# A change to a kernel

A Trainium2 kernel in raw Bass. Each change is traced through the code before it is run; then its result is given, and at the end why.

## The inputs

The reference program's inputs, by name, type and shape:

~~~text
L0_attn_x: float32 [16, 512, 128]
L0_attn_W_in: float32 [128, 512]
L0_attn_W_xp: float32 [256, 129]
L0_attn_W_B: float32 [64, 256]
L0_attn_W_C: float32 [64, 256]
L0_attn_W_out: float32 [256, 128]
L0_attn_D: float32 [256]
L0_attn_A_log: float32 []
L0_ffn_Wg: float32 [8, 128]
L0_ffn_ln_scale: float32 [8, 128]
L0_ffn_ln_bias: float32 [8, 128]
L0_ffn_W1: float32 [8, 128, 32]
L0_ffn_b1: float32 [8, 32]
L0_ffn_W2: float32 [8, 32, 128]
L0_ffn_b2: float32 [8, 128]
L1_attn_Wq: float32 [1024, 128]
L1_attn_Wk: float32 [1024, 128]
L1_attn_Wv: float32 [128, 128]
L1_attn_Wdl: float32 [192, 128]
L1_attn_Wdt: float32 [16, 128]
L1_attn_Wout: float32 [128, 128]
L1_attn_A_log: float32 [16]
L1_attn_dt_bias: float32 [16]
L1_attn_Lp: float32 [16, 12]
L1_attn_ln_g: float32 [128]
L1_attn_ln_b: float32 [128]
L1_ffn_wf: float32 [128, 128]
L1_ffn_uf: float32 [128, 128]
L1_ffn_bf: float32 [128]
L1_ffn_wi: float32 [128, 128]
L1_ffn_ui: float32 [128, 128]
L1_ffn_bi: float32 [128]
L1_ffn_wc: float32 [128, 128]
L1_ffn_uc: float32 [128, 128]
L1_ffn_bc: float32 [128]
L1_ffn_wo: float32 [128, 128]
L1_ffn_uo: float32 [128, 128]
L1_ffn_bo: float32 [128]
L1_ffn_in_c: float32 [128]
~~~

## The kernel

This version passes the check below. Parts that the changes do not touch are left out, as marked.

~~~python
import numpy as np
B, T, D = 16, 512, 128
TILES = T // 128
INNER, STATE = 256, 64
E, HID = 8, 32
H, HS, HD = 16, 64, 8
LEVELS = 10
CHUNK = 32
NODES = 32
EPS = 1e-5
BIG = 1e30
def _weight_columns():
    return {
        "Win": 2 * INNER, "wdelta": 2, "Dskip": 2, "A0": 1, "WgT": 32, "W1": E * HID,
        "lns": E, "lnb": E, "b1": 2, "Wout0": 2 * D, "W2": 2 * D, "b2": D,
        "Wvdw": 128 + 160 + 16 + 128, "dtb": H, "A1": H, "lng": D, "lnbias": D,
        "WoutT": D, "gates_c": 3 * D, "gate_b": 3, "uo": D, "bo": D, "c0": 1,
        "WinT": 2 * D, "WxpT": INNER, "WBC": INNER, "Lp": 160, "Wq": H * D // 2, "Wk": H * D // 2,
        "gates_x": 3 * D,
    }
def _const_columns():
    return {
        "ident": 128, "sel6": 128, "sel7": 128, "sel_last": 128, "left": 128, "right": NODES,
        "diag": CHUNK, "own_chunk": 4, "own_head": 4, "sum_heads": CHUNK,
        "alpha_mask": 4 * TILES, "beta_mask": TILES * 5, "rank": E, "expert": E * HID, "b2_part": 3,
    }
def _offsets(columns):
    at, out = 0, {}
    for name, width in columns.items():
        out[name] = (at, width)
        at += width
    return out, at
def build(nc, x, weights, consts, out):
# ... lines 34 to 40 left out
    with ExitStack() as ctx:
        def sb(name, cols, dt=fp32, rows=128):
            return ctx.enter_context(nc.sbuf_tensor(name, [rows, cols], dt))
# ... lines 44 to 50 left out
        def w(name, a=0, b=None, rows=128):
            at, width = wat[name]
            t = W if at < kept else gx
            at -= 0 if at < kept else kept
            return t[0:rows, at + a:at + (width if b is None else b)]
        def k(name, a=0, b=None, rows=128):
            at, width = cat[name]
            return K[0:rows, at + a:at + (width if b is None else b)]
        def tile(t, n, width=128):
            return t[:, n * width:(n + 1) * width]
# ... lines 61 to 64 left out
        Gh = sb("Gh", H * 128, fp32r)
        Gl = sb("Gl", H * 128, fp32r)
        GT = sb("GT", H * 128)
# ... lines 68 to 71 left out
        neg_a1 = sb("neg_a1", H)
# ... lines 73 to 92 left out
        ohT = lgT
        lv = sb("lv", 4 * 128 + 64)
        am = lv[0:32, :]
        mask_b = sb("mask_b", T, bf16, 32)
        oh_b = sb("oh_b", T, bf16, 32)
        x1 = sb("x1", T)
        st1 = sb("st1", TILES * 6)
        mv1 = sb("mv1", TILES * 2)
        sm1 = sb("sm1", 2 * TILES)
        st2 = sb("st2", TILES * 6)
        mv2 = sb("mv2", TILES * 2)
        sm2 = sb("sm2", 2 * TILES)
        skip = sb("skip", T)
        xn1 = sb("xn1", T)
        x1T = sb("x1T", T)
        VDW = 432
        vdw = sb("vdw", TILES * VDW)
        lam = sb("lam", TILES * 160)
        x1Th = sb("x1Th", T, fp32r)
        x1Tl = sb("x1Tl", T, fp32r)
        cgt = sb("cgt", 64)
# ... lines 114 to 120 stand in the diff
        lam_own = sb("lam_own", 64 * 6)
        member = sb("member", NODES)
        left_t = sb("left_t", 128)
        rbit = sb("rbit", 5)
        ones_to = sb("ones_to", 6)
        own_coef = sb("own_coef", 6)
        vp = sb("vp", 2048)
        vbd = sb("vbd", TILES * 512)
        rs = sb("rs", 2048)
        ms = sb("ms", 2048)
        nodes = ms
        yt, ytT, ob = rs[:, 0:T], rs[:, T:2 * T], skip
        tf, ti, tg = ms[:, 0:T], ms[:, T:2 * T], rs[:, 3 * T:4 * T]
        ym = sb("ym", 2 * 512)
        dts = pair[:, 0:10 * 64]
        lvs = sb("lvs", 128)
        cell = sb("cell", T)
        hx_dram = nc.dram_tensor("hx_scratch", (B, 128, T), fp32, kind="Internal").ap()
        res_dram = nc.dram_tensor("res_scratch", (B, 128, T), fp32, kind="Internal").ap()
        res = sb("res", T)
        WQ, WK = w("Wq"), w("Wk")
# ... lines 142 to 145 left out
        end_res = free[7:14] + [tile(vp, n, T) for n in range(4)] + [tile(gx, n, T) for n in range(5, 9)] + [res[:, :]]
        c_out = sp0
        P0 = [psum(f"p0_{n}") for n in range(3)]
        P1 = [psum(f"p1_{n}") for n in range(5)]
        names = """loaded heads_loaded folded basis setup_ps setup_ev setup_done G_ps G_ready Gh_ready Gl_ready
# ... lines 151 to 158 left out
            lev_diff lev_neg e4_ready alpha_steps beta_ready vp_ready r_ps r_copied m_ps m_copied
            gx_ps gx_copied cgrow_ready diff_ready diff_abs decay_ready own_steps lamx_ready nodes_ready nodesT_ready
# ... lines 161 to 164 left out
        R = {n: sem(n) for n in names}
        def later(i, n=0):
            return not (isinstance(i, int) and i == 0 and n == 0)
        def view(ap, spec, **sizes):
            return ap.rearrange(spec, **sizes)
        def spread(ap, shape):
            return ap.broadcast_to(shape)
# ... lines 172 to 183 left out
        def _(sp):
# ... lines 185 to 224 left out
            def after():
# ... lines 226 to 233 left out
                sp.wait_ge(R["r_ps"], 4 * B)
# ... lines 235 to 243 left out
        def _(pe):
            def before():
                pe.wait_ge(R["loaded"], 48)
                for n, half in enumerate(("B", "C")):
                    rows = slice(64 * n, 64 * n + 64)
                    for q in range(2):
                        mm = pe.matmul(P0[n][:, 256 * q:256 * q + 256],
                                       w("WxpT", 128 * q, 128 * q + 128)[rows, :], w("WBC")[rows, :],
                                       start=True, stop=True)
                mm.then_inc(R["setup_ps"], 1)
                for e in range(E):
                    mm = pe.matmul(P1[0][32 * (e % 4):32 * (e % 4) + 32, e // 4:e // 4 + 1],
                                   w("W1", HID * e, HID * e + HID), w("lnb", e, e + 1), start=True, stop=True)
                mm.then_inc(R["setup_ps"], 1)
                for q in range(2):
                    mm = pe.matmul(P1[1][:, 0:128], w("WinT", 128 * q, 128 * q + 128),
                                   spread(w("wdelta", q, q + 1), [128, 128]), start=(q == 0), stop=(q == 1))
                mm.then_inc(R["setup_ps"], 1)
                pe.wait_ge(R["setup_ev"], 2)
                for n in range(2):
                    for q in range(2):
                        mm = pe.matmul(P1[2][:, 256 * n:256 * n + 256], w("WinT", 128 * q, 128 * q + 128),
                                       tile(xi, n, 512)[:, 256 * q:256 * q + 256], start=(q == 0), stop=(q == 1))
                mm.then_inc(R["setup_ps"], 1)
                pe.wait_ge(R["setup_done"], 3)
            def fold_heads(a, b):
                pe.wait_ge(R["heads_loaded"], 16)
                for m in range(a, b):
# ... lines 272 to 274 left out
                    for a in range(4):
                        h = 4 * g + a
                        rows, cols = slice(HS * (h // 8), HS * (h // 8) + HS), slice(D * (h % 8), D * (h % 8) + D)
                        mm = pe.matmul(P1[m % 5][:, 128 * a:128 * a + 128], lhs[rows, cols], rhs[rows, cols],
                                       start=True, stop=True)
                    mm.then_inc(R["G_ps"], 1)
            def turn_x(j):
# ... lines 282 to 286 left out
                for n in range(TILES):
                    mm = pe.transpose(tile(P0[0], n), tile(xn, n), ident)
                mm.then_inc(R["xnT_ps"], 1)
# ... lines 290 to 294 left out
                for n in range(TILES):
                    mm = pe.transpose(tile(P0[1], n), tile(xh, n), ident)
                mm.then_inc(R["xhT_ps"], 1)
# ... lines 298 to 305 left out
            def project(j, bank, free, value, lhs, done):
                pe.wait_ge(R[free], value)
                pe.matmul(P0[bank][:, :], lhs, xnT[:, :], start=True, stop=True).then_inc(R[done], 1)
# ... lines 309 to 334 left out
            def out0(j):
# ... lines 336 to 338 left out
                for n in range(TILES):
                    o, t = tile(P0[2], n), slice(128 * n, 128 * n + 128)
# ... lines 341 to 344 left out
                    mm = pe.matmul(o, oh_b[0:24, t], b2_b[0:24, :], start=False, stop=True)
                mm.then_inc(R["out0_ps"], 1)
            def turn_x1(j):
# ... lines 348 to 352 left out
                for n in range(TILES):
                    mm = pe.transpose(tile(P1[0], n), tile(xn1, n), ident)
                mm.then_inc(R["x1T_ps"], 1)
            def values(j):
                pe.wait_ge(R["x1T_ready"], j + 1)
                for n, free in enumerate(("dlam_ready", "ym_ready", "yt_ready", "x1Th_ready")):
# ... lines 359 to 366 left out
            def heads(i, a, b):
                for h in range(a, b):
                    if h < 4:
                        pe.wait_ge(R["vdw_ready"], 4 * i + h + 1)
                    else:
                        pe.wait_ge(R["gx_copied"], 16 * i + h - 2)
                    if h == 0:
                        pe.wait_ge(R["x1Tl_ready"], i + 1)
                        if not later(i):
                            pe.wait_ge(R["Gl_ready"], 1)
                    pe.matmul(head_bank(h)[:, :], tile(Gl, h), x1Th[:, :], start=True, stop=False)
                    pe.matmul(head_bank(h)[:, :], tile(Gh, h), x1Tl[:, :], start=False, stop=False)
                    pe.matmul(head_bank(h)[:, :], tile(Gh, h), x1Th[:, :], start=False, stop=True).then_inc(R["gx_ps"], 1)
            def running_sums(i):
                pe.wait_ge(R["g_ready"], i + 1)
                g = dts[:, 576:640]
                pe.matmul(P1[2][:, 0:64], upto[:, :], g, start=True, stop=False)
                for n in range(1, TILES):
                    mm = pe.matmul(P1[2][:, H * n:64], spread(ones[:, 0:1], [128, 128]), g[:, 0:64 - H * n],
                                   start=False, stop=(n == TILES - 1))
                mm.then_inc(R["cgT_ps"], 1)
            def left_ends(i):
                pe.wait_ge(R["cgt_ready"], i + 1)
                pe.matmul(P1[2][:, 64:128], k("sel6"), cgt[:, :], start=True, stop=True)
                pe.matmul(P1[2][:, 128:192], k("sel7"), cgt[:, :], start=True, stop=True)
                pe.matmul(P1[2][:, 192:224], k("sel_last"),
                          view(cgt[:, :], "p (a b h) -> p a b h", a=2, b=2)[:, :, 0, :], start=True, stop=True)
                pe.matmul(P1[2][:, 224:240], k("sel_last"), cgt[:, 16:32], start=True, stop=True)\
# ... lines 395 to 413 stand in the diff
                    pe.wait_ge(R["G_ready"], 8)
                for g in range(4):
                    if g == 3:
                        pe.wait_ge(R["m_copied"], 4 * i + 1)
                    bank = P1[(4, 0, 3, 4)[g]]
                    for a in range(4):
                        h = 4 * g + a
                        mm = pe.matmul(bank[:, 120 * a:120 * a + 120], tile(GT, h),
                                       view(rs[:, 0:1920], "p (n c) -> p n c", c=128)[:, :, HD * h:HD * h + HD],
                                       start=True, stop=True)
                    mm.then_inc(R["m_ps"], 1)
            def pair_scores(i, n):
                if n == 0:
                    if later(i):
                        pe.wait_ge(R["ob_ready"], i)
                    pe.wait_ge(R["gx_copied"], 16 * i + 16)
                else:
                    pe.wait_ge(R["w_ready"], 4 * i + n)
                for c in range(4):
                    mm = pe.matmul(P1[1][32 * c:32 * c + 32, :], x1T[:, 128 * n + 32 * c:128 * n + 32 * c + 32],
                                   view(gx[:, :], "p (h t) -> p h t", h=H)[:, :, 128 * n + 32 * c:128 * n + 32 * c + 32],
                                   start=True, stop=True)
                mm.then_inc(R["s_ps"], 1)
            def pair_levels(i, n):
                if n == 0:
                    pe.wait_ge(R["lev_diff"], i + 1)
                    pe.wait_ge(R["nodesT_ready"], i + 1)
                else:
                    pe.wait_ge(R["dlam_ready"], 4 * i + n)
                pe.matmul(P1[2][:, :], k("left"), tile(nodesT, n, 512), start=True, stop=True).then_inc(R["lam_ps"], 1)
            def levels(i, n):
                pe.wait_ge(R["m_copied"], 4 * i + 4)
                if n > 0:
                    pe.wait_ge(R["lev_ready"], 4 * i + n)
                node = lambda a: tile(ms, a)
# ... lines 449 to 456 stand in the diff
            def chunk_values(i, n):
                if n > 0:
                    pe.wait_ge(R["ym_ready"], 4 * i + n)
                pe.wait_ge(R["m_copied"], 4 * i + 4)
                pe.wait_ge(R["w_ready"], 4 * i + n + 1)
                pe.wait_ge(R["vbd_ready"], i + 1)
                for g in range(4):
                    at = 512 * n + 128 * g
                    mm = pe.matmul(tile(P1[3], g), pair[:, at:at + 128], vbd[:, at:at + 128], start=True, stop=True)
                mm.then_inc(R["y1_ps"], 1)
            def chunk_sums(i, n):
                if n > 0:
                    pe.wait_ge(R["yt_ready"], 4 * i + n)
                pe.wait_ge(R["ym_ready"], 4 * i + n + 1)
                for c in range(4):
                    mm = pe.matmul(P1[4][32 * c:32 * c + 32, 0:128], k("sum_heads"),
                                   view(tile(ym, n % 2, 512), "p (g c v) -> p g c v", g=4, c=4)[:, :, c, :],
                                   start=True, stop=True)
                mm.then_inc(R["y2_ps"], 1)
            def turn_out(i):
                pe.wait_ge(R["w_ready"], 4 * i + 4)
                pe.wait_ge(R["yt_ready"], 4 * i + 4)
                for n in range(TILES):
                    mm = pe.transpose(tile(P1[1], n), tile(yt, n), ident)
                mm.then_inc(R["ytT_ps"], 1)
            def project_out(i):
                pe.wait_ge(R["ytT_ready"], i + 1)
                for n in range(TILES):
                    mm = pe.matmul(tile(P1[1], n), tile(ytT, n), w("WoutT"), start=True, stop=True)
                mm.then_inc(R["wo_ps"], 1)
# ... lines 487 to 498 left out
            def stages(i, j):
# ... lines 500 to 526 left out
                if i is not None:
                    heads(i, 14, H)
# ... lines 529 to 587 left out
            def cell_out():
                pe.wait_ge(R["c_ready"], B)
                pe.wait_ge(R["tf_ready"], B)
                for n in range(TILES):
                    mm = pe.matmul(tile(P0[0], n), tile(cell, n), w("uo"), start=True, stop=True)
                mm.then_inc(R["cp_ps"], 1)
            schedule(pe, stages, before, lambda: None)
        @block.scalar
        def _(act):
# ... lines 597 to 600 left out
            def before():
# ... lines 602 to 607 left out
                for n in range(2):
                    cp = act.activation(tile(xi, n, 512), P0[n][:, :], ACT.Copy)
                cp.then_inc(R["setup_ev"], 1)
                act.wait_ge(R["setup_ps"], 3)
                act.activation(Mdelta[:, :], P1[1][:, 0:128], ACT.Copy).then_inc(R["setup_ev"], 1)
                act.wait_ge(R["setup_ps"], 4)
                act.activation(MB[:, :], P1[2][:, 0:256], ACT.Copy).then_inc(R["setup_ev"], 1)
                act.activation(MC[:, :], P1[2][:, 256:512], ACT.Copy).then_inc(R["setup_ev"], 1)
# ... lines 616 to 618 left out
            def fold_heads(a, b):
                if a == 0:
                    act.wait_ge(R["heads_loaded"], 16)
                    act.activation(gates_xh[:, :], w("gates_x"), ACT.Copy).then_inc(R["gates_xh_ready"], 1)
                for m in range(a, b):
                    act.wait_ge(R["G_ps"], m + 1)
                    act.activation(tile((pair, GT)[m % 2], m // 2, 512), P1[m % 5][:, :], ACT.Copy, scale=HS ** -0.5)\
                        .then_inc(R["G_ready"], 1)
                if b == 8:
                    act.wait_ge(R["G_ready"], 8)
                    act.activation(Gh[:, :], pair[:, :], ACT.Copy).then_inc(R["Gh_ready"], 1)
# ... lines 630 to 639 left out
            def turned(j):
# ... lines 641 to 643 left out
                act.activation(xnT[:, :], P0[0][:, :], ACT.Copy).then_inc(R["xnT_ready"], 1)
# ... lines 645 to 647 left out
                act.activation(xhT[:, :], P0[1][:, :], ACT.Copy).then_inc(R["xhT_ready"], 1)
# ... lines 649 to 660 left out
            def xi_copy(j):
                if later(j):
                    act.wait_ge(R["yd1_ready"], j)
                for q, bank in ((0, 1), (1, 2)):
                    act.wait_ge(R[f"xi{q}_ps"], j + 1)
                    act.activation(tile(xi, q, T), P0[bank][:, :], ACT.Copy).then_inc(R[f"xi{q}_ready"], 1)
            def gates0(j):
                for q, bank in ((0, 1), (1, 2)):
# ... lines 669 to 671 left out
                    act.activation(tile(th, q, T), P0[bank][:, :], ACT.Tanh, scale=0.5).then_inc(R[f"th{q}_ready"], 1)
# ... lines 673 to 686 left out
            def turned1(i):
# ... lines 688 to 690 left out
                act.activation(x1T[:, :], P1[0][:, :], ACT.Copy).then_inc(R["x1T_ready"], 1)
            def high_part(i):
# ... lines 693 to 695 left out
                act.activation(x1Th[:, :], P1[0][:, :], ACT.Copy).then_inc(R["x1Th_ready"], 1)
            def values(i):
                if later(i):
                    act.wait_ge(R["vbd_ready"], i)
                if later(i):
                    act.wait_ge(R["vp_ready"], i)
                if later(i):
                    act.wait_ge(R["hx_stored"], 16 * i)
                for n in range(TILES):
                    act.wait_ge(R["vdw_ps"], 4 * i + n + 1)
                    act.activation(tile(vdw, n, VDW), P1[(2 + n) % 5][:, 0:VDW], ACT.Copy)\
                        .then_inc(R["vdw_ready"], 1)
            def heads(i, a, b):
                for h in range(a, b):
# ... lines 710 to 713 left out
                    act.activation(tile(gx, h, T), head_bank(h)[:, :], ACT.Copy).then_inc(R["gx_copied"], 1)
# ... lines 715 to 721 left out
            def lam_logs(i):
                if later(i):
                    act.wait_ge(R["nodes_ready"], i)
                if later(i):
                    act.wait_ge(R["alpha_steps"], 2 * i)
                act.wait_ge(R["vdw_ready"], 4 * i + 4)
                act.activation(view(lam[:, :], "p (k c) -> p k c", k=TILES),
                               view(vdw[:, :], "p (k c) -> p k c", k=TILES)[:, :, 128:288], ACT.Abs)\
                    .then_inc(R["lam_steps"], 1)
                act.wait_ge(R["lam_steps"], 3 * i + 1)
                act.activation(lam[:, :], lam[:, :], ACT.Exp, scale=-1.0).then_inc(R["lam_steps"], 1)
                act.wait_ge(R["lam_steps"], 3 * i + 2)
                act.activation(lam[:, :], lam[:, :], ACT.Ln, bias=1.0).then_inc(R["lam_steps"], 1)
            def own_values(i):
                if later(i):
                    act.wait_ge(R["y1_ps"], 4 * i)
                else:
                    act.wait_ge(R["vbd_zero"], 1)
                for c in range(4):
                    p = slice(32 * c, 32 * c + 32)
                    cp = act.activation(view(vbd[p, :], "p (n g c v) -> p n g c v", n=TILES, g=4, c=4)[:, :, :, c],
                                        view(view(vdw[p, :], "p (n c) -> p n c", n=TILES)[:, :, 0:128],
                                             "p n (g v) -> p n g v", g=4), ACT.Copy)
# ... lines 745 to 750 stand in the diff
                    act.wait_ge(R["diff_ready"], 4 * i + n + 1)
                    act.activation(tile(pair, n, 512), tile(pair, n, 512), ACT.Abs).then_inc(R["diff_abs"], 1)
            def pair_decay(i):
                for n in range(TILES):
                    act.wait_ge(R["diff_abs"], 4 * i + n + 1)
                    act.activation(tile(pair, n, 512), tile(pair, n, 512), ACT.Exp, scale=-1.0).then_inc(R["decay_ready"], 1)
            def left_halves(i, a, b):
                if a == 0 and later(i):
                    act.wait_ge(R["m_ps"], 4 * i)
                    act.wait_ge(R["ob_ready"], i)
                    act.wait_ge(R["c_ready"], B if isinstance(i, int) else i)
# ... lines 762 to 768 stand in the diff
                for g in range(4):
                    act.wait_ge(R["m_ps"], 4 * i + g + 1)
                    src = view(P1[(4, 0, 3, 4)[g]][:, 0:480], "p (a n e) -> p a n e", a=4, e=HD)
                    dst = view(ms[:, 0:1920], "p (n g a e) -> p g a n e", g=4, a=4, e=HD)[:, g]
                    for a in range(4):
                        cp = act.activation(dst[:, a], src[:, a], ACT.Copy)
                    cp.then_inc(R["m_copied"], 1)
            def project_out(i):
                act.wait_ge(R["ytT_ps"], i + 1)
                act.activation(ytT[:, :], P1[1][:, :], ACT.Copy).then_inc(R["ytT_ready"], 1)
            def recurrence(i, n):
                ps, done = (("f_ps", "tf_ready"), ("i_ps", "ti_ready"), ("g_ps", "tg_ready"))[n]
                act.wait_ge(R[ps], i + 1)
                act.activation((tf, ti, tg)[n][:, :], P0[n][:, :], ACT.Tanh, bias=w("gate_b", n, n + 1),
                               scale=(0.5, 0.5, 1.0)[n]).then_inc(R[done], 1)
            def end_tanh(b):
                act.wait_ge(R["end_sum"], b + 1)
                act.activation(end_hx[b], end_hx[b], ACT.Tanh).then_inc(R["end_tanh"], 1)
            def stages(i, j):
                if i is not None:
# ... lines 789 to 828 left out
                if i is not None:
                    heads(i, 14, H)
# ... lines 831 to 863 left out
        def _(dve):
            def before():
                norm0(0)
                second_norm0(0)
                dve.wait_ge(R["loaded"], 48)
                b2 = w("b2", rows=32)
                steps = [0]
                def step(ins):
                    steps[0] += 1
                    ins.then_inc(R["folded"], 1)
                    dve.wait_ge(R["folded"], steps[0])
                part, rest = am[:, 0:128], am[:, 128:256]
                step(dve.memset(am[:, 256:384], 0.0))
                for n in range(3):
                    step(dve.tensor_copy(b2_b[:, :], b2 if n == 0 else rest))
                    step(dve.tensor_copy(part, b2_b[:, :]))
                    step(dve.tensor_tensor(rest, b2 if n == 0 else rest, part, ALU.subtract))
                    step(dve.scalar_tensor_tensor(am[:, 256:384], part, k("b2_part", n, n + 1, 32), am[:, 256:384],
                                                  ALU.mult, ALU.add))
                step(dve.tensor_copy(b2_b[:, :], am[:, 256:384]))
                step(dve.tensor_copy(expert_b[:, :], k("expert", rows=32)))
# ... lines 885 to 890 stand in the diff
                step(dve.tensor_tensor(w1, w1, spread(w("lns").unsqueeze(2), [128, E, HID]), ALU.mult))
                dl = w("Wvdw", 128, 288)
                step(dve.tensor_tensor(dl, dl, w("Lp"), ALU.mult))
                step(dve.tensor_scalar(w("Wout0"), w("Wout0"), 0.5, None, ALU.mult))
                step(dve.tensor_scalar(w("gates_c"), w("gates_c"), 0.5, None, ALU.mult))
                step(dve.tensor_scalar(w("gate_b", 0, 2), w("gate_b", 0, 2), 0.5, None, ALU.mult))
                step(dve.tensor_scalar(cell[:, :], spread(w("c0"), [128, T]), 2.0, None, ALU.mult))
                dve.wait_ge(R["setup_done"], 1)
                step(dve.tensor_scalar(neg_a1[:, :], neg_a1[:, :], -1.0, None, ALU.mult))
                dve.sem_inc(R["setup_done"], 1)
                dve.wait_ge(R["setup_done"], 3)
            def node_vectors():
                steps = [0]
                def step(ins):
                    steps[0] += 1
                    ins.then_inc(R["basis"], 1)
                    dve.wait_ge(R["basis"], steps[0])
                step(dve.transpose(left_t[:, :], k("left")))
                step(dve.tensor_reduce(member[:, :], view(left_t[:, :], "p (c n) -> p n c", c=4), AX.X, ALU.add))
                step(dve.tensor_tensor(member[:, :], member[:, :], k("right"), ALU.add))
                at = 0
                for level in range(5, 0, -1):
                    count = CHUNK >> level
                    step(dve.tensor_reduce(rbit[:, level - 1:level], k("right", at, at + count), AX.X, ALU.add))
                    at += count
                step(dve.memset(ones_to[:, 0:1], 1.0))
                for level in range(1, 6):
                    step(dve.tensor_tensor(ones_to[:, level:level + 1], ones_to[:, level - 1:level],
                                           rbit[:, level - 1:level], ALU.mult))
                step(dve.scalar_tensor_tensor(own_coef[:, 0:5], ones_to[:, 1:6], -2.0, ones_to[:, 0:5], ALU.mult, ALU.add))
                step(dve.tensor_copy(own_coef[:, 5:6], ones_to[:, 5:6]))
                left = view(k("left"), "p (c s) -> p c s", c=4)
                step(dve.scalar_tensor_tensor(left, spread(k("own_chunk").unsqueeze(2), [128, 4, CHUNK]), k("diag", 31, 32),
                                              left, ALU.mult, ALU.add))
# ... lines 925 to 965 left out
            def top1(j):
# ... lines 967 to 973 left out
                dve.tensor_tensor(eq, lg, spread(mx.unsqueeze(2), [32, 16, E]), ALU.is_ge).then_inc(R["top1_steps"], 1)
                dve.wait_ge(R["top1_steps"], 7 * j + 3)
                dve.tensor_tensor(val, eq, spread(k("rank", rows=32).unsqueeze(1), [32, 16, E]), ALU.mult)\
# ... lines 977 to 981 left out
                for r in range(3):
                    last = dve.tensor_tensor(rows[:, :, r], val, spread(mx2.unsqueeze(2), [32, 16, E]), ALU.is_equal)
# ... lines 984 to 992 left out
            def delta(j):
# ... lines 994 to 996 left out
                dve.scalar_tensor_tensor(decay0[:, :], P0[0][:, :], 0.0, sp0[:, :], ALU.max, ALU.add)\
                    .then_inc(R["delta_ready"], 1)
            def scan_inputs(j):
                if later(j):
                    dve.wait_ge(R["out0_ps"], j)
                for q, bank in ((0, 0), (1, 1)):
                    dve.wait_ge(R[f"b{q}_ps"], j + 1)
                    dve.wait_ge(R[f"xi{q}_ready"], j + 1)
                    dve.tensor_tensor(tile(y, q, T), P0[bank][:, :], tile(xi, q, T), ALU.mult)\
                        .then_inc(R[f"bx{q}_ready"], 1)
            def scans(j):
                dve.wait_ge(R["decay0_ready"], j + 1)
                for q in range(2):
                    dve.wait_ge(R[f"bx{q}_ready"], j + 1)
                    dve.tensor_tensor_scan(tile(y, q, T), decay0[:, :], tile(y, q, T), 0.0, ALU.mult, ALU.add)\
                        .then_inc(R[f"h{q}_ready"], 1)
                for q, bank in ((0, 2), (1, 0)):
                    dve.wait_ge(R[f"c{q}_ps"], j + 1)
                    dve.wait_ge(R[f"h{q}_ready"], j + 1)
                    dve.tensor_tensor(tile(y, q, T), P0[bank][:, :], tile(y, q, T), ALU.mult)\
                        .then_inc(R[f"ch{q}_ready"], 1)
            def gate0(j, q):
                dve.wait_ge(R[f"th{q}_ready"], j + 1)
                dve.scalar_tensor_tensor(tile(th, q, T), tile(th, q, T), 1.0, P0[1 + q][:, :], ALU.add, ALU.mult)\
                    .then_inc(R[f"sz{q}_ready"], 1)
                dve.wait_ge(R[f"ch{q}_ready"], j + 1)
                dve.scalar_tensor_tensor(tile(y, q, T), tile(xi, q, T), w("Dskip", q, q + 1), tile(y, q, T),
                                         ALU.mult, ALU.add).then_inc(R[f"yd{q}_ready"], 1)
# ... lines 1025 to 1028 left out
            def sum0(j):
# ... lines 1030 to 1032 left out
                dve.tensor_tensor(x1[:, :], P0[2][:, :], xin[:, :], ALU.add).then_inc(R["x1_ready"], 1)
            def norm1(i):
# ... lines 1035 to 1037 left out
                if later(i):
                    dve.wait_ge(R["skip_ready"], i)
                    dve.wait_ge(R["r_ps"], 4 * i)
                normalise(xn1, x1, mv1, sm1[:, 4:8]).then_inc(R["xn1_ready"], 1)
# ... lines 1042 to 1044 left out
            def gate_inputs(i):
# ... lines 1046 to 1050 left out
                dve.tensor_tensor(heads(c(0)), view(vdw[:, :], "p (k c) -> p k c", k=TILES)[:, :, 288:304],
                                  spread(w("dtb").unsqueeze(1), [128, TILES, H]), ALU.add).then_inc(R["dt_in"], 1)
            def gates1(i):
# ... lines 1054 to 1056 left out
                dve.tensor_scalar(c(4), c(2), 1.0, 1.0, ALU.add, ALU.subtract).then_inc(R["dt_steps"], 1)
                dve.wait_ge(R["dt_act"], 3 * i + 3)
                dve.wait_ge(R["dt_steps"], 6 * i + 1)
                dve.scalar_tensor_tensor(c(5), c(4), 0.0, c(4), ALU.is_equal, ALU.add).then_inc(R["dt_steps"], 1)
                dve.scalar_tensor_tensor(c(6), c(4), 0.0, c(3), ALU.is_equal, ALU.add)
# ... lines 1062 to 1068 left out
                dve.scalar_tensor_tensor(c(8), c(0), 0.0, c(7), ALU.max, ALU.add).then_inc(R["dt_steps"], 1)
                dve.wait_ge(R["dt_steps"], 6 * i + 6)
                dve.tensor_tensor(heads(c(9)), heads(c(8)), spread(neg_a1[:, :].unsqueeze(1), [128, TILES, H]), ALU.mult)\
                    .then_inc(R["g_ready"], 1)
            def lam_sum(i):
                dve.wait_ge(R["lam_steps"], 3 * i + 3)
                l = view(lam[:, :], "p (k c) -> p k c", k=TILES)
                dve.scalar_tensor_tensor(l, view(vdw[:, :], "p (k c) -> p k c", k=TILES)[:, :, 128:288], 0.0, l,
                                         ALU.max, ALU.add).then_inc(R["lam_ready"], 1)
            def fold_own(i):
# ... lines 1079 to 1083 left out
                dve.tensor_tensor(own, spread(l[:, :, 0:1], [128, 64, 6]),
                                  spread(own_coef[:, :].unsqueeze(1), [128, 64, 6]), ALU.mult).then_inc(R["own_steps"], 1)
                dve.tensor_tensor(l[:, :, 1:6], l[:, :, 1:6],
                                  spread(rbit[:, :].unsqueeze(1), [128, 64, 5]), ALU.mult).then_inc(R["own_steps"], 1)
                dve.wait_ge(R["own_steps"], 2 * i + 2)
                dve.tensor_tensor(l[:, :, 1:6], l[:, :, 1:6], own[:, :, 0:5], ALU.add).then_inc(R["lamx_ready"], 1)
            def node_lams(i):
# ... lines 1091 to 1096 left out
                at = 0
                for level in range(5, 0, -1):
                    count = CHUNK >> level
                    dve.tensor_tensor(nd[:, :, at:at + count], spread(l[:, :, level:level + 1], [128, 64, count]),
                                      spread(member[:, at:at + count].unsqueeze(1), [128, 64, count]), ALU.mult)
                    at += count
                dve.tensor_copy(nd[:, :, at:at + 1], own[:, :, 5:6]).then_inc(R["nodes_ready"], 1)
# ... lines 1104 to 1113 left out
            def level_factors(i):
                dve.wait_ge(R["cgc_ps"], i + 1)
                P = P1[2]
                dve.tensor_tensor(view(lev[:, 0:128], "p (a m) -> p a m", a=2), view(P[:, 64:192], "p (a m) -> p a m", a=2),
                                  spread(cgt[:, :].unsqueeze(1), [128, 2, 64]), ALU.subtract)
                dve.tensor_tensor(view(lev[:, 128:192], "p (a b h) -> p a b h", a=2, b=2),
                                  spread(view(P[:, 192:224], "p (a h) -> p a h", a=2).unsqueeze(2), [128, 2, 2, H]),
                                  view(cgt[:, :], "p (a b h) -> p a b h", a=2, b=2), ALU.subtract)
                dve.tensor_tensor(view(lev[:, 192:256], "p (a h) -> p a h", a=TILES),
                                  spread(P[:, 224:240].unsqueeze(1), [128, TILES, H]),
                                  view(cgt[:, :], "p (a h) -> p a h", a=TILES), ALU.subtract).then_inc(R["lev_diff"], 1)
                dve.wait_ge(R["lev_diff"], i + 1)
                dve.scalar_tensor_tensor(lev[:, :], lev[:, :], -1.0, lev[:, :], ALU.mult, ALU.min)\
                    .then_inc(R["lev_neg"], 1)
            def level_weights(i):
                dve.wait_ge(R["lam_ready"], i + 1)
                for n in range(TILES):
                    last = dve.tensor_tensor(view(alpha[:, :], "p (l k h) -> p l k h", l=4, k=TILES)[:, :, n],
                                             view(lam[:, :], "p (k h l) -> p k l h", k=TILES, l=LEVELS)[:, n, 6:10],
                                             spread(view(k("alpha_mask"), "p (l k) -> p l k", l=4)[:, :, n:n + 1], [128, 4, H]),
                                             ALU.mult)
                last.then_inc(R["alpha_steps"], 1)
# ... lines 1136 to 1150 stand in the diff
                    dve.wait_ge(R["y1_ps"], 4 * i)
                dve.transpose(view(pair[:, :], "p (m t) -> p m t", t=CHUNK), spread(cgt[:, :].unsqueeze(2), [128, 64, CHUNK]))\
                    .then_inc(R["cgrow_ready"], 1)
            def pair_weights(i, n):
                dve.wait_ge(R["decay_ready"], 4 * i + n + 1)
                dve.wait_ge(R["lam_ps"], 4 * i + n + 1)
                dve.tensor_tensor(tile(pair, n, 512), tile(pair, n, 512), P1[2][:, :], ALU.mult)\
                    .then_inc(R["dlam_ready"], 1)
                dve.wait_ge(R["s_ps"], 4 * i + n + 1)
                dve.wait_ge(R["dlam_ready"], 4 * i + n + 1)
                dve.tensor_tensor(tile(pair, n, 512), tile(pair, n, 512), P1[1][:, :], ALU.mult)\
                    .then_inc(R["w_ready"], 1)
            def level_sum(i, n):
                dve.wait_ge(R["lev_ps"], 4 * i + n + 1)
                al = view(alpha[:, :], "p (l k h) -> p k l h", l=4, k=TILES)[:, n]
                runs = [[(0, 0, 2)], [(0, 0, 3)], [(0, 0, 2), (2, 3, 1)], [(0, 0, 4)]][n]
                for at, level, count in runs:
                    o = view(lv[:, 128 * at:128 * (at + count)], "p (l h e) -> p l h e", l=count, e=HD)
                    p = view(P1[0][:, 128 * at:128 * (at + count)], "p (l h e) -> p l h e", l=count, e=HD)
                    last = dve.tensor_tensor(o, p, spread(al[:, level:level + count].unsqueeze(3), [128, count, H, HD]),
                                             ALU.mult)
                last.then_inc(R["lev_ready"], 1)
                dve.wait_ge(R["lev_ready"], 4 * i + n + 1)
                count = sum(r[2] for r in runs)
                dve.tensor_reduce(lvs[:, :], view(lv[:, 0:128 * count], "p (l v) -> p v l", l=count), AX.X, ALU.add)\
                    .then_inc(R["levsum_ready"], 1)
            def own_heads(i, n):
# ... lines 1178 to 1180 left out
                dve.tensor_tensor(view(tile(ym, n % 2, 512), "p (m a e) -> p m a e", m=16, a=4),
                                  view(P1[3][:, :], "p (m a e) -> p m a e", m=16, a=4),
                                  spread(k("own_head").unsqueeze(1).unsqueeze(3), [128, 16, 4, HD]), ALU.mult)\
                    .then_inc(R["ym_ready"], 1)
            def tile_sum(i, n):
# ... lines 1186 to 1190 left out
                dve.tensor_tensor(tile(yt, n), lvs[:, :], P1[4][:, 0:128], ALU.add).then_inc(R["yt_ready"], 1)
            def attention_out(i):
                dve.wait_ge(R["wo_ps"], i + 1)
                dve.wait_ge(R["skip_ready"], i + 1)
                dve.tensor_tensor(ob[:, :], P1[1][:, :], skip[:, :], ALU.add).then_inc(R["ob_ready"], 1)
# ... lines 1196 to 1201 left out
            def recurrence(i):
# ... lines 1203 to 1205 left out
                dve.scalar_tensor_tensor(tf[:, :], tf[:, :], 1.0, cell[:, :], ALU.add, ALU.mult)
                dve.wait_ge(R["tg_ready"], i + 1)
                dve.wait_ge(R["ti_ready"], i + 1)
                dve.scalar_tensor_tensor(ti[:, :], ti[:, :], 1.0, tg[:, :], ALU.add, ALU.mult).then_inc(R["ig_ready"], 1)
                dve.wait_ge(R["ig_ready"], i + 1)
                dve.wait_ge(R["g_ps"], i + 1)
                dve.scalar_tensor_tensor(cell[:, :], tf[:, :], 0.5, ti[:, :], ALU.mult, ALU.add).then_inc(R["c_ready"], 1)
            def cell_out():
                dve.wait_ge(R["cp_ps"], 1)
                dve.tensor_tensor(view(c_out[:, :], "p (k d) -> p k d", d=D), view(P0[0][:, :], "p (k d) -> p k d", d=D),
                                  spread(w("bo").unsqueeze(1), [128, TILES, D]), ALU.add).then_inc(R["cp_ready"], 1)
            def end_add(b):
# ... lines 1218 to 1220 left out
                dve.tensor_tensor(end_hx[b], end_hx[b], end_res[b], ALU.add).then_inc(R["end_add"], 1)
# ... lines 1222 to 1301 left out
                    end_add(b)
                norm2(B - 1)
                end_add(B - 1)
            schedule(dve, stages, before, after)
        @block.gpsimd
        def _(pool):
            def residual(j):
                pool.wait_ge(R["x1_ready"], j + 1)
                if later(j):
                    pool.wait_ge(R["res_stored"], 16 * j)
                pool.tensor_tensor(view(res[:, :], "p (k d) -> p k d", d=D), view(x1[:, :], "p (k d) -> p k d", d=D),
                                   spread(w("lnbias").unsqueeze(1), [128, TILES, D]), ALU.add).then_inc(R["res_init"], 1)
            def pair_differences(i):
                pool.wait_ge(R["loaded"], 48)
                pool.wait_ge(R["cgrow_ready"], i + 1)
                for n in range(TILES):
                    pw = view(tile(pair, n, 512), "p (m t) -> p m t", t=CHUNK)
                    pool.tensor_tensor(pw, pw, spread(cgt[:, H * n:H * n + H].unsqueeze(2), [128, H, CHUNK]), ALU.subtract)\
                        .then_inc(R["diff_ready"], 1)
            def level_values(i):
                if later(i):
# ... lines 1323 to 1335 stand in the diff
            def keep_skip(i):
                pool.wait_ge(R["loaded"], 48)
                if later(i):
                    pool.wait_ge(R["ob_ready"], i)
                pool.tensor_copy(skip[:, :], xn1[:, :]).then_inc(R["skip_ready"], 1)
            def finish(i):
                pool.wait_ge(R["n_ready"], i + 1)
                pool.tensor_tensor(view(skip[:, :], "p (k d) -> p k d", d=D), view(skip[:, :], "p (k d) -> p k d", d=D),
                                   spread(w("lng").unsqueeze(1), [128, TILES, D]), ALU.mult).then_inc(R["ng_ready"], 1)
                pool.wait_ge(R["ng_ready"], i + 1)
                pool.tensor_tensor(res[:, :], res[:, :], skip[:, :], ALU.add).then_inc(R["res_ready"], 1)
            def end_sum(b):
                pool.tensor_tensor(end_hx[b], end_hx[b], c_out[:, :], ALU.add).then_inc(R["end_sum"], 1)
            def stages(i, j):
                if i is None:
                    return
                pair_differences(i)
                level_values(i)
                if later(i):
                    finish(i - 1)
                residual(i)
                keep_skip(i)
                if j is None:
                    pool.wait_ge(R["cp_ready"], 1)
                    for group, (a, b) in enumerate(GROUPS):
# ... lines 1361 to 1367 left out
def _pack(columns, parts):
    at, width = _offsets(columns)
    out = np.zeros((128, width), np.float32)
    for name, a in parts.items():
        out[:a.shape[0], at[name][0]:at[name][0] + a.shape[1]] = a
    return out
def _consts():
# ... lines 1375 to 1377 left out
    end6, end7 = 64 * (p // 64) + 31, np.full(128, 63)
    left = np.zeros((128, 128), np.float32)
    right = np.zeros((128, NODES), np.float32)
    at = 0
    for level in range(5, 0, -1):
        size = 1 << level
        for m in range(CHUNK // size):
            inside = (q // size == m)
            first = q % size < size // 2
            right[:, at] = inside & ~first
            for chunk in range(4):
                left[32 * chunk + at, :] = inside & first & (c == chunk)
            at += 1
# ... lines 1391 to 1395 left out
    beta = np.zeros((128, TILES, 5), np.float32)
    beta[:, :, 0] = (p < 32)[:, None]
    beta[:, :, 1] = ((p >= 64) & (p < 96))[:, None]
    beta[:, :, 2] = (p < 64)[:, None]
    beta[:, 0::2, 3] = 1
    beta[:, 0:2, 4] = 1
# ... lines 1402 to 1404 left out
    parts = {
# ... lines 1406 to 1412 left out
        "alpha_mask": alpha.reshape(128, -1), "beta_mask": beta.reshape(128, -1),
# ... lines 1414 to 1417 left out
def kernel(**inputs):
# ... lines 1419 to 1424 left out
    heads = lambda v: _np.concatenate([_columns_of(v[:H * HS // 2], HS), _columns_of(v[H * HS // 2:], HS)], 0)
    w_xp = a["L0_attn_W_xp"]
    parts = {
# ... lines 1428 to 1435 left out
        "Wvdw": _np.concatenate([a["L1_attn_Wv"].T,
                                 a["L1_attn_Wdl"].reshape(H, 12, D)[:, :LEVELS].reshape(-1, D).T,
# ... lines 1438 to 1458 left out
~~~

## The check

Each version is built for the chip and then run in the instruction-level simulator with its race detector on. The run must end, and the outputs must be finite and agree with the reference within bounds. A version can fail by a data race, a semaphore race, a deadlock, NaN or inf, wrong values, a read of memory that it has not written, or a refusal by the build. The simulator fills memory that was never written with NaN and refuses most reads of bytes that still belong to an earlier tile.

## Change 1, to the kernel above

~~~diff
--- before.py
+++ after.py
@@ -114,7 +114,6 @@
         lev = sb("lev", 256)
         e4 = sb("e4", 256)
         alpha = sb("alpha", 256)
-        beta = sb("beta", TILES * 5 * H)
         gx = sb("gx", H * T)
         pair = sb("pair", TILES * 512)
         nodesT = sb("nodesT", TILES * 512)
@@ -395,19 +394,24 @@
                     .then_inc(R["cgc_ps"], 1)
             def left_halves(i):
                 pe.wait_ge(R["vp_ready"], i + 1)
-                for n in range(TILES):
-                    if n < 3:
-                        pe.wait_ge(R["gx_copied"], 16 * i + 14 + n)
-                    else:
-                        pe.wait_ge(R["r_copied"], 4 * i + 1)
-                    bank = P1[(3, 4, 0, 3)[n]]
-                    if n == 1:
-                        pe.matmul(bank[:, 384:512], tile(xn1, 0), vp[:, 512:640], start=True, stop=False)
-                        pe.matmul(bank[:, 384:512], tile(xn1, 1), vp[:, 1024:1152], start=False, stop=True)
-                    at = (0, 640, 1152, 1664)[n]
-                    cols = 512 if n in (0, 2) else 384
-                    pe.matmul(bank[:, 0:cols], tile(xn1, n), vp[:, at:at + cols], start=True, stop=True)\
-                        .then_inc(R["r_ps"], 1)
+                low, high, at = slice(0, 64), slice(64, 128), (0, 512, 896, 1280)
+                pe.wait_ge(R["gx_copied"], 16 * i + 15)
+                for n in range(TILES):
+                    if n == 2:
+                        pe.wait_ge(R["gx_copied"], 16 * i + 16)
+                    low_mm = pe.matmul(P1[(3, 0)[n // 2]][:, 256 * (n % 2):256 * (n % 2) + 256], tile(xn1, n)[low, :],
+                                       vp[low, at[n]:at[n] + 256], start=True, stop=True)
+                    high_mm = pe.matmul(tile(P1[4], n), tile(xn1, n)[high, :], vp[high, at[n]:at[n] + 128],
+                                        start=True, stop=True)
+                    if n % 2 == 1:
+                        low_mm.then_inc(R["r_ps"], 1)
+                high_mm.then_inc(R["r_ps"], 1)
+                pe.wait_ge(R["r_copied"], 4 * i + 1)
+                for a, n in enumerate((0, 2)):
+                    pe.matmul(tile(P1[3], a), tile(xn1, n), vp[:, at[n] + 256:at[n] + 384], start=True, stop=True)
+                pe.matmul(tile(P1[3], 2), tile(xn1, 0), vp[:, 384:512], start=True, stop=False)
+                pe.matmul(tile(P1[3], 2), tile(xn1, 1), vp[:, at[1] + 256:at[1] + 384], start=False, stop=True)\
+                    .then_inc(R["r_ps"], 1)
             def node_matrices(i):
                 pe.wait_ge(R["r_copied"], 4 * i + 4)
                 if not later(i):
@@ -449,8 +453,8 @@
                 bank = P1[0]
                 for c in range(2):
                     pe.matmul(bank[64 * c:64 * c + 64, 0:128], x1T[:, 128 * n + 64 * c:128 * n + 64 * c + 64],
-                              node(4 * n + c), start=True, stop=True)
-                full = [4 * n + 2] + [[], [3], [7], [11, 7]][n]
+                              node((2 * n, 8 + n)[c]), start=True, stop=True)
+                full = [2 * n + 1] + [[], [12], [14], [13, 14]][n]
                 for a, m in enumerate(full):
                     mm = pe.matmul(bank[:, 128 * (a + 1):128 * (a + 2)], tile(x1T, n), node(m), start=True, stop=True)
                 mm.then_inc(R["lev_ps"], 1)
@@ -745,6 +749,8 @@
                 cp.then_inc(R["vbd_ready"], 1)
             def level_decay(i):
                 act.wait_ge(R["lev_neg"], i + 1)
+                if later(i):
+                    act.wait_ge(R["vp_ready"], i)
                 act.activation(e4[:, :], lev[:, :], ACT.Exp).then_inc(R["e4_ready"], 1)
             def pair_distance(i):
                 for n in range(TILES):
@@ -762,7 +768,7 @@
                 for n in range(a, b):
                     cols = 384 if n == 3 else 512
                     act.wait_ge(R["r_ps"], 4 * i + n + 1)
-                    act.activation(rs[:, 512 * n:512 * n + cols], P1[(3, 4, 0, 3)[n]][:, 0:cols], ACT.Copy)\
+                    act.activation(rs[:, 512 * n:512 * n + cols], P1[(3, 0, 4, 3)[n]][:, 0:cols], ACT.Copy)\
                         .then_inc(R["r_copied"], 1)
             def node_matrices(i):
                 act.wait_ge(R["nodesT_ready"], i + 1)
@@ -885,6 +891,8 @@
                 step(dve.memset(oh[:, :], 0.0))
                 step(dve.memset(ones[:, :], 1.0))
                 step(dve.tensor_tensor_scan(upto[:, :], spread(ones[:, 0:1], [128, 128]), ident, 0.0, ALU.mult, ALU.add))
+                half = k("beta_mask", 0, 1)
+                step(dve.tensor_tensor(half, half, k("beta_mask", 1, 2), ALU.add))
                 dve.wait_ge(R["setup_ps"], 2)
                 step(dve.tensor_tensor(bias_u[:, :], P1[0][:, 0:2], w("b1"), ALU.add))
                 w1 = view(w("W1"), "p (e h) -> p e h", e=E)
@@ -1136,15 +1144,8 @@
                 dve.wait_ge(R["e4_ready"], i + 1)
                 dve.wait_ge(R["alpha_steps"], 2 * i + 1)
                 dve.tensor_tensor(alpha[:, :], alpha[:, :], e4[:, :], ALU.mult).then_inc(R["alpha_steps"], 1)
-                bt = view(beta[:, :], "p (k s h) -> p k s h", k=TILES, s=5)
-                bm = view(k("beta_mask"), "p (k s) -> p k s", k=TILES)
-                e = view(e4[:, :], "p (l k h) -> p k l h", l=4, k=TILES)
-                if later(i):
-                    dve.wait_ge(R["vp_ready"], i)
-                dve.tensor_tensor(bt[:, :, 0:2], spread(e[:, :, 0:1], [128, TILES, 2, H]),
-                                  spread(bm[:, :, 0:2].unsqueeze(3), [128, TILES, 2, H]), ALU.mult)
-                dve.tensor_tensor(bt[:, :, 2:5], e[:, :, 1:4],
-                                  spread(bm[:, :, 2:5].unsqueeze(3), [128, TILES, 3, H]), ALU.mult).then_inc(R["beta_ready"], 1)
+                dve.wait_ge(R["alpha_steps"], 2 * i + 2)
+                dve.tensor_scalar(e4[:, 0:64], e4[:, 0:64], k("beta_mask", 0, 1), None, ALU.mult).then_inc(R["beta_ready"], 1)
             def token_rows(i):
                 dve.wait_ge(R["cgt_ready"], i + 1)
                 if later(i):
@@ -1323,13 +1324,13 @@
                     pool.wait_ge(R["r_ps"], 4 * i)
                 pool.wait_ge(R["beta_ready"], i + 1)
                 at = 0
-                for n, runs in enumerate((((0, 5),), ((0, 3), (4, 1)), ((0, 4),), ((0, 3),))):
+                for n, runs in enumerate((((0, 4),), ((0, 2), (3, 1)), ((0, 3),), ((0, 2),))):
                     v = view(vdw[:, VDW * n:VDW * n + 128], "p (h e) -> p h e", e=HD)
-                    bt = view(beta[:, 80 * n:80 * n + 80], "p (s h) -> p s h", h=H)
-                    for slot, count in runs:
+                    e = view(e4[:, :], "p (l k h) -> p k l h", l=4, k=TILES)[:, n]
+                    for level, count in runs:
                         last = pool.tensor_tensor(view(vp[:, at:at + 128 * count], "p (s h e) -> p s h e", s=count, e=HD),
                                                   spread(v.unsqueeze(1), [128, count, H, HD]),
-                                                  spread(bt[:, slot:slot + count].unsqueeze(3), [128, count, H, HD]),
+                                                  spread(e[:, level:level + count].unsqueeze(3), [128, count, H, HD]),
                                                   ALU.mult)
                         at += 128 * count
                 last.then_inc(R["vp_ready"], 1)
~~~

### Trace

1. Hunks in order.
 - `beta` (320 columns) is removed.
 - PE `left_halves`: new order, half-row matmuls into P1[3], P1[0], P1[4]; `vp` offsets (0, 512, 896, 1280); `gx_copied`, `r_copied` and `r_ps` re-placed.
 - PE `levels`: new node numbers.
 - ACT `level_decay`: adds a wait on `vp_ready`.
 - ACT `left_halves`: bank order (3, 0, 4, 3).
 - DVE setup: folds column 1 of `beta_mask` into column 0.
 - DVE `level_weights`: the `beta` block gives way to an in-place mask on `e4[:, 0:64]`.
 - Pool `level_values`: reads `e4` instead of `beta`, with new runs.

2. Does `vp` end up where PE reads it? Pool trips:
 - n=0, run (0,4): l0..l3 at 0..511.
 - n=1, (0,2) then (3,1): l0 512, l1 640, l3 768; end 896.
 - n=2, (0,3): l0 896, l1 1024, l2 1152; end 1280.
 - n=3, (0,2): l0 1280, l1 1408; end 1536.
 The starts equal `at`, and 1536 fits in 2048. The reads `at[n] + 256` give 256 (tile 0 l2) and 1152 (tile 2 l2); the pair 384 and 768 gives tile 0 l3 plus tile 1 l3. All match.

3. Are the masks preserved? Old slot 0 was level 0 with p<32, slot 1 level 0 with 64<=p<96, slot 2 level 1 with p<64; slots 3 and 4 selected tiles only. `half` becomes the sum of columns 0 and 1, which are tile 0 slots 0 and 1 in `"p (k s)"` order: ones on 0..31 and 64..95. The view `"p (l k h)"` puts level 0 of all four tiles in columns 0..63, the columns multiplied. The low matmul over rows 0..63 therefore yields slot 0 and, for l1, slot 2; the high matmul over rows 64..127 yields slot 1. Levels 2 and 3 are restricted by which tiles are taken. The sums agree.

4. Do the node numbers follow? Copies to `rs`, in 128-column units:
 - P1[3] gives 0 (tile 0 low l0), 1 (tile 0 l1), 2 and 3 the same for tile 1.
 - P1[0] gives 4..7 for tiles 2 and 3.
 - P1[4] gives 8..11, the high l0 of tiles 0..3.
 - P1[3] again gives 12 (tile 0 l2), 13 (tile 2 l2), 14 (l3 sum).
 `levels` takes 2n for c=0, 8+n for c=1 and 2n+1 for l1. The extras are [12] for n=1 (l2), [14] for n=2 (l3), [13, 14] for n=3 (l2, l3). `level_sum` has runs 0..2 for n=1, (0,0,2),(2,3,1) for n=2 and 0..3 for n=3, the same order. The copies still fill 512+512+512+384 = 1920 columns, as the 15-node view needs.

5. Can a new PE write hit a bank whose head is still being copied? Old waits 14, 15, 16 guarded banks 3, 4, 0; `head_bank` itself is left out. The new `gx_copied` wait of 16i+15 comes before banks 3 and 4 are touched, and 16i+16 before bank 0 at n=2. Each bank keeps at least its old guard.

6. Do the `r_ps` counts signal the right banks? At n=1 `low_mm` increments to 1 after both pairs of P1[3]. At n=3 it increments to 2 with P1[0] full. The last `high_mm` gives 3 with P1[4] full. After `r_copied` reaches 4i+1, the three blocks of P1[3] are rewritten and the last matmul gives 4. ACT waits 4i+n+1 and reads 3, 0, 4, 3 in step. During copy 0 the matmuls of `left_halves` touch only banks 4 and 0; during copy 1 only 4 and 3, with 3 already copied; during copy 2 only 3. No bank has two engines at once. The Trainium skill's TensorE page states that matmuls start and complete in program order, so r_ps = 4 also covers the earlier reads of `vp` and `xn1` that `norm1` and the pool wait on.

7. Do the half-row matmuls break the row-tile rule? The PSUM page warns that different row tiles must not write one bank at the same time. Low rows go to P1[3] and P1[0], high rows only to P1[4]. The full-row rewrite of P1[3] follows the copy of its low results, and `node_matrices` waits for all four copies. Operands start at partitions 0 and 64 on both sides. The one accumulating pair, `tile(P1[3], 2)`, runs start=True then start=False back to back, with no other start between them, so its bits survive.

8. Does the earlier wait close a cycle? PE needs gx_copied 15 and 16, which come from heads PE itself issues in `heads(i, 14, H)`. The first result now waits for 15 instead of 14, and the second for 16. The left-out stage order decides whether ACT tries `left_halves` between heads 13 and 15; the printed lines show no such order. The r_copied wait for the fourth product existed before.

9. Is `e4` safe across batches? Within batch i, the alpha product reads `e4` and raises alpha_steps to 2i+2; DVE waits for that before the in-place product, so the read is finished. Pool waits `beta_ready`, which follows both DVE's write and, through `e4_ready`, ACT's write of columns 64..255. For the next batch ACT's new wait `vp_ready >= i` holds its overwrite until pool batch i-1 is done, and that pool work followed DVE's reads. At i=0 nothing precedes. In pool batch i-1 `level_values` itself waits only on beta_ready and earlier r_ps, behind `pair_differences` on `cgrow_ready` and the pool work of earlier batches, so the wait is likely satisfiable.

10. What left with the DVE block? Its `vp_ready` wait guarded `beta`, now gone. DVE also still inherits that order, because it waits `e4_ready` i+1, raised after ACT's own `vp_ready` wait. No printed line names `beta` any more.

11. Is the setup step sound? `dve.wait_ge(R["loaded"], 48)` precedes it, `step` waits each `folded` count, and nothing printed reads `beta_mask` earlier. The counter is local, so the extra step shifts it consistently; any outside reader of `folded` is left out. The later [128, 1] fp32 operand is a legal pointer scalar on VectorE. Pool operands are SBUF only, and the `e4` slice has steps 64, 1, 0 in place of 16, 1, 0, the same rank.

12. Every index and mask follows through to `level_sum`. The riskiest new access is the pool's read of `e4` against ACT's next overwrite; `act.wait_ge(R["vp_ready"], i)` closes it. The remaining doubt is the left-out stage order and any fixed `folded` count. The forecast is a pass.

Verdict before the run: it passes the check (chance of passing: 87 in 100).

### Result

The version passed the check. It also gave the right result on a Trainium2 chip.

## Why change 1 passed

A near version failed with a data race:

~~~text
PsumBankConflict: PSUM bank conflict (core 0): PE WRITE(p1_3) and the earlier PE WRITE(p1_3) both use PSUM bank 6, partitions 0-31, and nothing orders them: the earlier instruction is PE instruction #176 and engine PE is only synchronized with PE instructions through #170. PSUM collision: two Tensor Engine matmuls from different row tiles (stationary operands at SBUF partitions 0 and 64, tiling mode 64x128) write the same PSUM bank quadrant (partitions 0-127 and 0-127) without ordering. The PE array runs different row tiles of one tiling mode concurrently; on trn2 this is NRT error 1004 (PSUM_COLLISION) at 4 or more fp32 columns per matmul and silently wrong sums at 1-2 columns.
[cut]
~~~

From that version to this one:

~~~diff
--- before.py
+++ after.py
@@ -395,21 +395,22 @@
             def left_halves(i):
                 pe.wait_ge(R["vp_ready"], i + 1)
-                low, high = slice(0, 64), slice(64, 128)
-                for n in range(TILES):
-                    if n < 3:
-                        pe.wait_ge(R["gx_copied"], 16 * i + 14 + n)
-                    else:
-                        pe.wait_ge(R["r_copied"], 4 * i + 1)
-                    bank = P1[(3, 4, 0, 3)[n]]
-                    at = (0, 512, 896, 1280)[n]
-                    pe.matmul(view(bank[:, :], "p (a b c) -> p a b c", a=2, b=2)[:, :, 0, :], tile(xn1, n)[low, :],
-                              view(vp[low, at:at + 256], "p (a c) -> p a c", a=2), start=True, stop=True)
-                    mm = pe.matmul(bank[:, 128:256], tile(xn1, n)[high, :], vp[high, at:at + 128], start=True, stop=True)
-                    if n in (0, 2):
-                        mm = pe.matmul(bank[:, 384:512], tile(xn1, n), vp[:, at + 256:at + 384], start=True, stop=True)
-                    if n == 1:
-                        pe.matmul(bank[:, 384:512], tile(xn1, 0), vp[:, 384:512], start=True, stop=False)
-                        mm = pe.matmul(bank[:, 384:512], tile(xn1, 1), vp[:, at + 256:at + 384], start=False, stop=True)
-                    mm.then_inc(R["r_ps"], 1)
+                low, high, at = slice(0, 64), slice(64, 128), (0, 512, 896, 1280)
+                pe.wait_ge(R["gx_copied"], 16 * i + 15)
+                for n in range(TILES):
+                    if n == 2:
+                        pe.wait_ge(R["gx_copied"], 16 * i + 16)
+                    low_mm = pe.matmul(P1[(3, 0)[n // 2]][:, 256 * (n % 2):256 * (n % 2) + 256], tile(xn1, n)[low, :],
+                                       vp[low, at[n]:at[n] + 256], start=True, stop=True)
+                    high_mm = pe.matmul(tile(P1[4], n), tile(xn1, n)[high, :], vp[high, at[n]:at[n] + 128],
+                                        start=True, stop=True)
+                    if n % 2 == 1:
+                        low_mm.then_inc(R["r_ps"], 1)
+                high_mm.then_inc(R["r_ps"], 1)
+                pe.wait_ge(R["r_copied"], 4 * i + 1)
+                for a, n in enumerate((0, 2)):
+                    pe.matmul(tile(P1[3], a), tile(xn1, n), vp[:, at[n] + 256:at[n] + 384], start=True, stop=True)
+                pe.matmul(tile(P1[3], 2), tile(xn1, 0), vp[:, 384:512], start=True, stop=False)
+                pe.matmul(tile(P1[3], 2), tile(xn1, 1), vp[:, at[1] + 256:at[1] + 384], start=False, stop=True)\
+                    .then_inc(R["r_ps"], 1)
             def node_matrices(i):
                 pe.wait_ge(R["r_copied"], 4 * i + 4)
@@ -453,6 +454,6 @@
                 for c in range(2):
                     pe.matmul(bank[64 * c:64 * c + 64, 0:128], x1T[:, 128 * n + 64 * c:128 * n + 64 * c + 64],
-                              node(4 * n + c), start=True, stop=True)
-                full = [4 * n + 2] + [[], [3], [7], [11, 7]][n]
+                              node((2 * n, 8 + n)[c]), start=True, stop=True)
+                full = [2 * n + 1] + [[], [12], [14], [13, 14]][n]
                 for a, m in enumerate(full):
                     mm = pe.matmul(bank[:, 128 * (a + 1):128 * (a + 2)], tile(x1T, n), node(m), start=True, stop=True)
@@ -768,5 +769,5 @@
                     cols = 384 if n == 3 else 512
                     act.wait_ge(R["r_ps"], 4 * i + n + 1)
-                    act.activation(rs[:, 512 * n:512 * n + cols], P1[(3, 4, 0, 3)[n]][:, 0:cols], ACT.Copy)\
+                    act.activation(rs[:, 512 * n:512 * n + cols], P1[(3, 0, 4, 3)[n]][:, 0:cols], ACT.Copy)\
                         .then_inc(R["r_copied"], 1)
             def node_matrices(i):
~~~

The easiest place to break was the use of separate products over rows 0–63 and rows 64–127 in `left_halves`. Two such matmuls are different row tiles. The PSUM page says different row tiles cannot access one bank at the same time and leaves the ordering to software; the near version's message states the same rule as a data race.

The near version sent both halves to the same `bank`: the `low` product through the strided view, then the `high` product into `bank[:, 128:256]`, with nothing between them. The message names P1[3] (`p1_3`), stationary operands at partitions 0 and 64, tiling mode 64x128; disjoint columns did not help.

Here `low_mm` writes `P1[(3, 0)[n // 2]]` and `high_mm` writes only `tile(P1[4], n)`, so no bank receives both row tiles in this phase. The full-row products return to P1[3] only after `pe.wait_ge(R["r_copied"], 4 * i + 1)`; that copy follows `r_ps` from the last low product there. The changed node numbers and `P1[(3, 0, 4, 3)[n]]` carry the new layout: low results in nodes 0–7, high in 8–11, the rest in 12–14. The run passed, and the chip gave the right result.

The trace in hindsight. Step 7 decided it: low rows go to P1[3] and P1[0], high rows to P1[4], and P1[3] is rewritten after its copy. Step 5 says "Each bank keeps at least its old guard"; recounted, the old waits were 14 for bank 3, 15 for bank 4, 16 for bank 0, against 15, 15, 16 now, so it holds. Step 11's "nothing printed reads `beta_mask` earlier" holds too. Step 10's "No printed line names `beta` any more" is false as written: `_consts` still builds a host array of that name for `beta_mask`. Only the SBUF tensor `beta` is gone from the printed lines of `build`, so the conclusion is unharmed. Step 8 rested on the left-out stage order, step 5 on the left-out `head_bank`, and step 11 on possible outside readers of `folded`; the pass settles those doubts for this run.

To carry over. When a matmul is split into products over different partition ranges of its operands, check that products from different row tiles of one tiling mode do not write the same PSUM bank quadrant, or that a wait or an explicit drain stands between their writes; disjoint columns of one bank are not enough.
